# A change to a kernel

A Trainium2 kernel in raw Bass for eight cores. Each change is traced through the code before it is run; then its result is given, and at the end why.

## The inputs

From the reference program:

~~~python
kernel_name = 'mk_seq_postln_d1_jaxref_r4_c762b7'
~~~

The reference program's inputs, by name, type and shape, before any split over the cores:

~~~text
L0_attn_x: float32 [2, 2048, 256]
L0_attn_ln1_g: float32 [256]
L0_attn_ln1_b: float32 [256]
L0_attn_Wq: float32 [256, 1024]
L0_attn_Wk: float32 [256, 1024]
L0_attn_Wv: float32 [256, 1024]
L0_attn_Wo: float32 [1024, 256]
L0_attn_ln2_g: float32 [256]
L0_attn_ln2_b: float32 [256]
L0_attn_Wf1: float32 [256, 1024]
L0_attn_Wf2: float32 [1024, 256]
L0_ffn_q_w: float32 [256, 256]
L0_ffn_q_b: float32 [256]
L0_ffn_k_w: float32 [256, 128]
L0_ffn_k_b: float32 [128]
L0_ffn_v_w: float32 [256, 128]
L0_ffn_v_b: float32 [128]
L0_ffn_o_w: float32 [256, 256]
L0_ffn_o_b: float32 [256]
L0_ffn_router_w: float32 [256, 8]
L0_ffn_router_b: float32 [8]
L0_ffn_w1: float32 [8, 256, 512]
L0_ffn_b1: float32 [8, 512]
L0_ffn_w2: float32 [8, 512, 256]
L0_ffn_b2: float32 [8, 256]
~~~

## The kernel

This version passes the check below. Parts that the changes do not touch are left out, as marked.

~~~python
from contextlib import ExitStack
import concourse.bass as bass
from concourse import mybir
F32 = mybir.dt.float32
BF16 = mybir.dt.bfloat16
U32 = mybir.dt.uint32
F32R = mybir.dt.float32r
ACT = mybir.ActivationFunctionType
ALU = mybir.AluOpType
AX = mybir.AxisListType
P = 128
B, T, D = 2, 2048, 256
ST = 512
NT = ST // P
STEPS = T // ST
CORES = B * STEPS
DC = D // P
H = 16
DH = 64
PAIRS = H // 2
DF = 1024
FC = DF // P
LAT = D // 2
KPH = LAT // H
VW = KPH + 1
PARTS = 2
E = 8
EF = 2 * D
# ... lines 29 to 38 left out
        self.sem, self.n = sem, 0
# ... lines 40 to 42 left out
def linear_attention_stage(nc, a, scratch, x3_own):
    ctx = ExitStack()
    with ctx:
        def sb(name, shape, dt=F32):
            return ctx.enter_context(nc.sbuf_tensor(name, shape, dt))
        def bank(name):
            return ctx.enter_context(nc.psum_tensor(name, [P, 512], F32))
        def sem(name):
            return ctx.enter_context(nc.semaphore(name))
        wk, wq, wv = (sb(n, [P, 2, DC, H * DH], F32R) for n in ("wk", "wq", "wv"))
        wf1 = sb("wf1", [P, 2, DC, DF], F32R)
        wf2 = sb("wf2", [P, 2, FC, D], F32R)
        wo = sb("wo", [P, PAIRS, D])
        qw, kw, vw = (sb(n, [P, DC, LAT]) for n in ("qw", "kw", "vw"))
        ln1g, ln1b, ln2g, ln2b = (sb(n, [P, DC]) for n in ("ln1g", "ln1b", "ln2g", "ln2b"))
        qb, kb = sb("qb", [LAT, 1]), sb("kb", [LAT, 1])
        vb = sb("vb", [P, LAT])
# ... lines 60 to 63 left out
        x_norm = sb("x_norm", [P, NT, D])
        x = sb("x", [P, NT, D])
        xn = sb("xn", [P, NT, D])
        feat_parts = sb("feat_parts", [P, 2, DC, ST], F32R)
# ... lines 68 to 75 left out
        ex = sb("ex", [P, 2, ST])
        feat = ex
        qT = sb("qT", [P, PAIRS, ST])
        kT = sb("kT", [P, PAIRS, ST])
        work = sb("work", [P, 8, ST])
# ... lines 81 to 89 left out
        feat2_parts = sb("feat2_parts", [P, 2, DC, ST], F32R)
        hidden_parts = sb("hidden_parts", [P, 2, 2, ST], F32R)
        vt = sb("vt", [P, H, DH + 1])
        den = sb("den", [P, 2, 2, 4])
        state = sb("state", [P, PAIRS, 2, DH + 1])
        x1 = sb("x1", [P, NT, D])
        y = x1
        x3 = sb("x3", [P, NT, D])
        parts = [sb("parts", [P, PARTS, ST], F32R)[:, :, :], qT[:, 0:PARTS, :].bitcast(F32R)]
# ... lines 99 to 111 left out
        w_ld = sem("w_ld")
# ... lines 113 to 144 left out
        FFN = [bank[:, 0:D] for bank in (NUM[0], NUM[1], U, TR)]
# ... lines 146 to 154 left out
        def _(sp):
# ... lines 156 to 159 left out
            sp.dma_start(wo[:, :, :], by_chunk(a["L0_attn_Wo"])).then_inc(w_ld, 16)
            for dst, name in ((kw, "L0_ffn_k_w"), (vw, "L0_ffn_v_w")):
                sp.dma_start(dst[:, :, :], by_chunk(a[name])).then_inc(w_ld, 16)
            q_cols = by_chunk(a["L0_ffn_q_w"]).rearrange("p c (h d) -> p c h d", h=H)
            for c in range(DC):
                sp.dma_start(qw[:, c, :].rearrange("p (h d) -> p h d", h=H), q_cols[:, c, :, 0:KPH]).then_inc(w_ld, 16)
            def store_values(g):
                sp.wait_ge(v2_taken, g + 1)
                sp.dma_start(scratch["v"][:, g * NT:(g + 1) * NT, :], vst[:, :, :]).then_inc(v_stored, 16)
            sp.wait_ge(ones_made, 1)
            minus_ones = hidden_parts[:, :, :, :].rearrange("p a b s -> p (a b s)").bitcast(F32)
            sp.dma_start(scratch["k"][:, STACKED, :, :], minus_ones).then_inc(ones_stored, 16)
            sp.dma_start(scratch["q"][:, STACKED, :, :], minus_ones[:, 0:ST]).then_inc(ones_stored, 16)
            for g in range(STEPS + 1):
# ... lines 174 to 176 left out
                for j in range(STACKED):
                    if g < STEPS:
                        sp.dma_start(scratch["k"][:, j, :, g * ST:(g + 1) * ST], parts[0][:, K_ROWS[j], :].bitcast(F32)).then_inc(parts_stored, 16)
                    else:
                        sp.dma_start(scratch["q"][:, j, :, :], parts[1][:, Q_ROWS[j], :].bitcast(F32)).then_inc(parts_stored, 16)
# ... lines 182 to 186 left out
        def _(pool):
# ... lines 188 to 206 left out
            def split_late(i, w, name):
                src = by_chunk(a[name])
                n = w.shape[2] // 2
                for half in range(2):
                    rows = slice(half * n, half * n + n)
                    stage = x3[:, :, :].rearrange("p t d -> p (t d)").rearrange("p (c k) -> p c k", c=n)
                    pool.dma_start(stage, src[:, rows, :]).then_inc(late_ld, 16)
                    loaded.n += 16
                    pool.wait_ge(late_ld, loaded.n)
                    for k in range(2):
                        part = (slice(None), slice(k * 512, k * 512 + 512)) if n == 1 else (slice(2 * k, 2 * k + 2), slice(None))
                        high, low = (w[:, m, rows, :][:, part[0], part[1]] for m in range(2))
                        pool.tensor_copy(high, stage[:, part[0], part[1]]).then_inc(late_split[i], 1)
                        pool.wait_ge(late_split[i], 4 * half + 2 * k + 1)
                        pool.tensor_tensor(low, stage[:, part[0], part[1]], high, ALU.subtract).then_inc(late_split[i], 1)
# ... lines 222 to 228 left out
            def body(g, first, last):
# ... lines 230 to 239 left out
                root1(1, slice(0, NT - 1), 2 * g + 1)
                root1(1, slice(NT - 1, NT), 2 * g + 2)
# ... lines 242 to 250 left out
            root1(2, slice(0, NT - 1), STEPS)
            root1(2, slice(NT - 1, NT), STEPS + 1)
        W_ALL = 16 * 5
        @block.vector
        def _(v):
            own = Steps(dve)
            def split_input(i, half):
                w = (wk, wq)[i]
                cols = slice(512 * half, 512 * half + 512)
                v.wait_ge(in_ld[i], 16)
                for c in range(DC):
                    v.tensor_copy(w[:, 0, c, cols], staged(i)[:, c, cols]).then_inc(in_split[i], 1)
                v.wait_ge(in_split[i], 4 * half + 2)
                for c in range(DC):
                    v.tensor_tensor(w[:, 1, c, cols], staged(i)[:, c, cols], w[:, 0, c, cols],
                                    ALU.subtract).then_inc(in_split[i], 1)
            def split_feat(g, c):
# ... lines 268 to 272 left out
                v.tensor_tensor(feat_parts[:, 1, c, :], feat[:, c, :], feat_parts[:, 0, c, :], ALU.subtract).then_inc(feat_split, 1)
# ... lines 274 to 281 left out
            def normalise(k, g, src, dst):
                v.wait_ge(rstd_ready[k], g + 1)
                for t in range(NT):
                    v.tensor_scalar(dst[:, t, :], src(t), meanvar[:, t, 0:1], rstd[:, t:t + 1],
                                    ALU.subtract, ALU.mult).then_inc(norm_ready[k], 1)
            def statistics1(k, tiles, source, counts):
# ... lines 288 to 294 left out
                cols = slice(tiles[0], tiles[-1] + 1)
                v.tensor_scalar(var_eps1[:, cols], meanvar1[:, cols, 1], EPS_LN, None, ALU.add).then_inc(var_ready[k], 1)
            def residual_statistics(g, tiles):
                statistics1(1, tiles, u_taken, lambda t: g * U_USES + (3 * t + 3 if t < NT - 1 else U_USES))
            def normalise1(k, tiles, done):
                v.wait_ge(rstd_ready[k], done)
                for t in tiles:
                    v.tensor_scalar(x3[:, t, :], y_tile(t), meanvar1[:, t, 0:1], rstd1[:, t:t + 1],
                                    ALU.subtract, ALU.mult).then_inc(norm_ready[k], 1)
# ... lines 304 to 315 left out
            def update(g, ch, half, use):
                v.wait_ge(u_full, g * U_USES + use + 1)
                pairs = slice(4 * half, 4 * half + 4)
                for o in range(2):
                    rows = slice(o * DH, (o + 1) * DH)
                    add = v.tensor_tensor(state[rows, pairs, o, :], state[rows, pairs, o, :],
                                          U[rows, 0:4 * (DH + 1)].rearrange("p (i w) -> p i w", i=4), ALU.add)
# ... lines 323 to 337 left out
            def residual(g, ch, use):
# ... lines 339 to 341 left out
                v.tensor_tensor(x1[:, ch, :], U[:, 0:D], x[:, ch, :], ALU.add).then_inc(u_taken, 1)
            def next_values(g):
# ... lines 344 to 346 left out
                v.tensor_tensor(vst[:, :, :], V2[:, :].rearrange("p (t n) -> p t n", t=NT),
                                vb[:, :].rearrange("p (o n) -> p o n", o=1).broadcast_to([P, NT, LAT]), ALU.add).then_inc(v2_taken, 1)
            def split_first(g):
# ... lines 350 to 352 left out
                place = g // STEPS
                own.mark(v.tensor_copy(parts[place][:, 0, :], proj[:, place, :]))
            def split_others(g):
                place = g // STEPS
                v.wait_ge(dve, own.n)
                v.tensor_tensor(parts[place][:, 1, :], proj[:, place, :], parts[place][:, 0, :],
                                ALU.subtract).then_inc(parts_ready, 1)
# ... lines 360 to 368 left out
            def split_feat2(g):
                for c in range(DC):
# ... lines 371 to 373 left out
                    v.tensor_tensor(feat2_parts[:, 1, c, :], feat2[:, c, :], feat2_parts[:, 0, c, :],
                                    ALU.subtract).then_inc(feat2_split, 1)
            def split_hidden(g, j):
# ... lines 377 to 384 left out
                v.tensor_tensor(low, gelu[j % 3], high,
                                ALU.subtract).then_inc(hidden_split, 1)
# ... lines 387 to 505 left out
        def _(s):
# ... lines 507 to 509 left out
            s.dma_start(qb[:, :], a["L0_ffn_q_b"].rearrange("(h e d) -> h e d", h=H, e=2)[:, 0, :]
# ... lines 511 to 513 left out
            s.dma_start(vb[:, :], a["L0_ffn_v_b"].rearrange("(o n) -> o n", o=1).broadcast_to([P, LAT])).then_inc(small_ld, 16)
# ... lines 515 to 599 left out
        def _(pe):
# ... lines 601 to 654 left out
            def turn_keys(g, ch, half):
                if ch:
                    pe.wait_ge(o_taken, g * 8 + 2 * ch - 1 + half)
                elif half:
                    pe.wait_ge(keys_taken, g * 8 + 1)
                elif g:
                    pe.wait_ge(ffn_taken, g * NT)
                turn([kT[:, 4 * half + i, ch * P:(ch + 1) * P] for i in range(4)], keys_turned)
            def scores(g, ch, half):
# ... lines 664 to 667 left out
                for i in range(4):
                    pair = 4 * half + i
                    for o in range(2):
                        rows = slice(o * DH, (o + 1) * DH)
                        last = pe.matmul(KQ[o][:, i * P:(i + 1) * P], kT[rows, pair, ch * P:(ch + 1) * P],
                                         qT[rows, pair, ch * P:(ch + 1) * P], start=True, stop=True)
# ... lines 674 to 688 left out
            def output_pair(g, ch, half, i):
                n = 2 * ch + half
                if i == 0:
                    if n:
                        pe.wait_ge(o_ready, g * 8 + n)
                    elif g:
# ... lines 695 to 711 left out
            def turn_outputs(g, ch, half):
# ... lines 713 to 718 left out
                elif ch < NT - 1:
# ... lines 720 to 724 left out
            def attention_out(g, ch, use):
                free_update_bank(g, use)
                if g == 0 and ch == 0:
                    pe.wait_ge(w_ld, W_ALL)
                pe.wait_ge(o_taken, g * 8 + 2 * ch + 2)
                project(U[:, 0:D], lambda c: oT[:, c, :], lambda c: wo[:, c, :], u_full, PAIRS)
            def next_values(g):
                pe.wait_ge(norm_taken[2], g * DC + DC)
                for t in range(NT):
                    for c in range(DC):
                        last = pe.matmul(V2[:, t * LAT:(t + 1) * LAT], feat3[:, c, t * P:(t + 1) * P], vw[:, c, :],
# ... lines 736 to 744 left out
            def body(g, first, last):
# ... lines 746 to 783 left out
                state_update(g, NT - 1, 1, 3 * NT - 2)
                turn_outputs(g, NT - 1, 1)
                if not first:
                    next_keys(g - 1, g * 8 + 8)
                attention_out(g, NT - 1, 3 * NT - 1)
                if not last:
                    pe.wait_ge(v_taken, g * 8 + 8)
                    if not first:
                        pe.wait_ge(proj_taken, g)
                    for n in range(K_EARLY):
                        key_projection(g + 1, n)
                for c in range(DC):
                    turn_norm(1, g, c, x3)
                if last:
                    next_values(g - 1)
                if not last:
                    for n in range(K_EARLY, PAIRS):
                        key_projection(g + 1, n)
                def hidden(j):
                    if j == 0:
                        pe.wait_ge(feat2_split, g * DC + DC)
                        if first:
                            pe.wait_ge(late_split[1], 8)
                            pe.wait_ge(late_split[2], 8)
                    if j >= 4:
                        pe.wait_ge(hidden_ready, g * FC + j - 3)
                    elif last:
                        pe.wait_ge(proj_taken, g)
                        if j == 3:
                            pe.wait_ge(v2_taken, g)
                    else:
                        pe.wait_ge(k_phi, (g + 1) * PAIRS + PAIRS - 3 + j)
                    split_project(HIDDEN_BANKS[j % 4][:, :], lambda i, c: wf1[:, i, c, j * P:(j + 1) * P],
                                  lambda i, c: feat2_parts[:, i, c, :], hidden_full)
                def hidden_out(j):
                    pe.wait_ge(hidden_split, g * FC + j + 1)
                    if j == 0:
                        pe.wait_ge(o_ready, g * 8 + 8)
                        pe.wait_ge(u_taken, g * U_USES + U_USES)
                        pe.wait_ge(norm_taken[1], g * DC + DC)
                    for t in range(NT):
                        for k, (h, w) in enumerate(((0, 0), (0, 1), (1, 0))):
                            last_mm = pe.matmul(FFN[t], hidden_parts[:, j % 2, h, t * P:(t + 1) * P], wf2[:, w, j, :],
                                                start=(j == 0 and k == 0), stop=(j == FC - 1 and k == 2))
                        if j == FC - 1:
                            last_mm.then_inc(ffn_full, 1)
                    if j < FC - 1:
                        last_mm.then_inc(hidden_used, 1)
                for j in range(4):
                    hidden(j)
                for j in range(4, FC):
                    hidden_out(j - 4)
                    hidden(j)
                for j in range(FC - 4, FC):
                    hidden_out(j)
                    if j >= FC - 3 and j < FC - 1 and not last:
                        query_projection(g + 1, j - FC + 3)
            pe.wait_ge(made, 3)
            for c in range(DC):
                turn_norm(0, 0, c, xn)
            for n in range(PAIRS):
                if n % 4 == 0:
                    pe.wait_ge(in_split[0], n + 4)
                key_projection(0, n)
            pe.wait_ge(in_split[1], 8)
            pe.wait_ge(set_up, 2)
            for g in range(STEPS):
                body(g, g == 0, g == STEPS - 1)
            for c in range(DC):
                turn_norm(2, STEPS - 1, c, x3)
            pe.wait_ge(own_added, STEPS)
            for c in range(DC):
                turn_norm(3, 0, c, x3_own)
            next_keys(STEPS - 1, STEPS * 8)
            own_queries()
            next_values(STEPS - 1)
KEY_TILES = T // P
RG = 32
GROUPS = P // RG
UNITS = 2 * NT
# ... lines 864 to 877 stand in the diff
    turns = max(h - 1, 0) + (1 if h and u >= TURNED_AFTER else 0)
    sums = max(h - 3, 0) + (1 if h >= 3 and u >= SUMMED_AFTER else 0)
    return h * UNITS + u + turns + sums
def turn_slot(h):
    return raw_slot(h + 1, TURNED_AFTER) - 1 if h < H - 1 else raw_slot(H - 1, UNITS - 1) + 1
def sum_slot(h):
    return raw_slot(h + 3, SUMMED_AFTER) - 1 if h < H - 3 else turn_slot(H - 1) + 1 + h - (H - 3)
class ExpertConstants:
    def __init__(self, nc, ctx):
        def sb(name, shape, dt=F32):
            return ctx.enter_context(nc.sbuf_tensor(name, shape, dt))
        self.ow, self.rw = sb("ow", [P, D]), sb("rw", [P, DC, E])
        self.ob, self.b1 = sb("ob", [P, DC]), sb("b1", [P, E, EC])
        self.rb, self.b2 = sb("rb", [P, NT, E]), sb("b2", [E, D])
        self.ident = sb("c_ident", [P, P])
        self.iota_i, self.iota = sb("iota_i", [P, E], mybir.dt.int32), sb("iota", [P, E])
        self.minus_half = sb("c_minus_half", [P, 1])
        self.ao = sb("ao", [LAT, ST])
        self.ld = ctx.enter_context(nc.semaphore("c_ld"))
        self.made = ctx.enter_context(nc.semaphore("c_made"))
        self.LD = 16 * (5 + NT)
def load_expert_constants(sp, a, ec):
    sp.dma_start(ec.ow[:, :], a["L0_ffn_o_w"][0:LAT, :]).then_inc(ec.ld, 16)
    sp.dma_start(ec.rw[:, :, :], a["L0_ffn_router_w"].rearrange("(c p) e -> p c e", p=P)).then_inc(ec.ld, 16)
    sp.dma_start(ec.b2[:, :], a["L0_ffn_b2"]).then_inc(ec.ld, 16)
    sp.dma_start(ec.ob[:, :], a["L0_ffn_o_b"].rearrange("(c p) -> p c", p=P),
                 allow_slow_non_contiguous=True).then_inc(ec.ld, 16)
    sp.dma_start(ec.b1[:, :, :], a["L0_ffn_b1"].rearrange("e (j p) -> p e j", p=P),
                 allow_slow_non_contiguous=True).then_inc(ec.ld, 16)
    for t in range(NT):
        sp.dma_start(ec.rb[:, t, :], a["L0_ffn_router_b"].rearrange("(o n) -> o n", o=1).broadcast_to([P, E])).then_inc(ec.ld, 16)
def make_expert_constants(pool, ec):
    pool.iota(ec.iota_i[:, :], pattern=[[1, E]], base=0, channel_multiplier=0).then_inc(ec.made, 1)
    pool.wait_ge(ec.made, 3)
    pool.tensor_copy(ec.iota[:, :], ec.iota_i[:, :]).then_inc(ec.made, 1)
    pool.memset(ec.minus_half[:, :], -0.5).then_inc(ec.made, 1)
    pool.wait_ge(ec.made, 5)
    pool.wait_ge(ec.ld, ec.LD)
def softmax_attention_stage(nc, a, scratch, w1, w2, ec):
    ctx = ExitStack()
    with ctx:
        def sb(name, shape, dt=F32):
            return ctx.enter_context(nc.sbuf_tensor(name, shape, dt))
        def ps(name, shape, dt=F32):
            return ctx.enter_context(nc.psum_tensor(name, shape, dt))
# ... lines 923 to 940 stand in the diff
        AV = ps("av", [P, 512])
# ... lines 942 to 969 stand in the diff
                    for i in range(2):
# ... lines 971 to 999 stand in the diff
            pool.affine_select(out=ec.ident[:, :], in_=ec.ident[:, :], compare_op=ALU.not_equal, fill=1.0, base=0,
                               pattern=[[-1, P]], channel_multiplier=1).then_inc(ec.made, 1)
            pool.wait_ge(v_set, 1)
            pool.wait_ge(v_ld, 16)
            pool.tensor_copy(v_all[:, :, :, 0:KPH].rearrange("p c h d -> p (c h) d"),
                             v_in.rearrange("p c (h d) -> p (c h) d", d=KPH)).then_inc(v_set, 1)
            pool.memset(pick[:, :], 0.0).then_inc(picked, 1)
            for q in range(PARTIALS):
                pool.wait_ge(picked, q + 1)
                pool.affine_select(out=pick[:, :], in_=pick[:, :], compare_op=ALU.not_equal, fill=1.0, base=-q * VM,
# ... lines 1010 to 1021 stand in the diff
                    pool.wait_ge(shift_ld[h % 2], h // 2 * SHIFT_LD)
                high, low = (top_rows[:, h % 2, i, :] for i in range(2))
                pool.tensor_copy(high, top[:, h % 2, :]).then_inc(rows_high, 1)
                pool.wait_ge(rows_high, h + 1)
                pool.tensor_tensor(low, top[:, h % 2, :], high, ALU.subtract).then_inc(rows_ready, 1)
# ... lines 1027 to 1039 stand in the diff
                n = raw_slot(h, u)
                v.wait_ge(slot_full, n + 1)
                v.tensor_reduce(tops[:, h % 2, half, tile:tile + 1], S1[n % 2][:, :], axis=AX.X, op=ALU.max).then_inc(slot_taken, 1)
            def take_rows(h):
                n = turn_slot(h)
                if h >= 2:
                    v.wait_ge(rows_ready, h - 1)
                v.wait_ge(slot_full, n + 1)
                v.tensor_reduce(top[:, h % 2, :], S1[n % 2][0:NT, 0:2 * P].rearrange("t (f s) -> t s f", f=2),
                                axis=AX.X, op=ALU.max).then_inc(slot_taken, 1)
            def take_sums(h):
                n = sum_slot(h)
                v.wait_ge(slot_full, n + 1)
                v.tensor_copy(sums[:, h, :, :], S1[n % 2][:, 0:NT * VW].rearrange("p (t w) -> p t w", t=NT)).then_inc(slot_taken, 1)
            def weigh_outputs(heads, count, done):
                v.wait_ge(slot_taken, sum_slot(heads.stop - 1) + 1)
                v.reciprocal(shares[:, heads, :, :], sums[:, heads, :, KPH:VW]).then_inc(shares_ready, 1)
                v.wait_ge(shares_ready, done)
                v.tensor_tensor(ao_rows[:, :, heads, :].rearrange("p t h d -> p h t d"), sums[:, heads, :, 0:KPH],
                                shares[:, heads, :, :].broadcast_to([P, count, NT, KPH]), ALU.mult).then_inc(ao_ready, 1)
            for h in range(H):
                for u in range(UNITS):
                    if h and u == TURNED_AFTER:
                        take_rows(h - 1)
                    if h >= 3 and u == SUMMED_AFTER:
                        take_sums(h - 3)
                    maxima(h, u)
# ... lines 1067 to 1073 stand in the diff
            v.wait_ge(ao_turned, 1)
            v.tensor_copy(ec.ao[:, :], AO_TURNED[:, :]).then_inc(av_clear, 1)
            v.wait_ge(av_clear, 2)
        @block.scalar
        def _(s):
            def take_output(h):
                s.wait_ge(av_quad, (h + 1) * QUADS)
                if h >= 2:
                    s.wait_ge(slot_full, sum_slot(h - 2) + 1)
# ... lines 1083 to 1088 stand in the diff
                if r % KEY_TILES == 2 and r >= KEY_TILES:
                    take_output(r // KEY_TILES - 1)
            take_output(H - 1)
        @block.tensor
        def _(pe):
            def free_slot(n):
                if n >= 2:
                    pe.wait_ge(slot_taken, n - 1)
                return S1[n % 2]
            def raw(h, u):
                tile, half = divmod(u, 2)
                if u == 0:
                    pe.wait_ge(stack_ld[h], STACK_LD)
                into = free_slot(raw_slot(h, u))
                for part in range(2):
# ... lines 1104 to 1110 stand in the diff
                into = free_slot(turn_slot(h))
                if h == 0:
                    pe.wait_ge(ec.made, 2)
                for half in range(2):
                    last = pe.transpose(into[0:NT, half * P:(half + 1) * P], tops[:, h % 2, half, :], ec.ident[:, :])
                last.then_inc(slot_full, 1)
            def sum_parts(h):
                pe.wait_ge(av_taken, h + 1)
                into = free_slot(sum_slot(h))
                if h == 0:
                    pe.wait_ge(picked, PARTIALS + 1)
                for t in range(NT):
                    last = pe.matmul(into[:, t * VW:(t + 1) * VW], av_out[:, h % 2, t * P:(t + 1) * P], pick[:, :],
                                     start=True, stop=True)
                last.then_inc(slot_full, 1)
            def ahead(i):
                h, u = divmod(i, UNITS)
                if h < H:
                    raw(h, u)
                if 1 <= h <= H and u == TURNED_AFTER - 1:
                    turn_tops(h - 1)
                if 3 <= h <= H + 1 and u == SUMMED_AFTER - 1:
                    sum_parts(h - 3)
            def shifted(r):
# ... lines 1135 to 1147 stand in the diff
                if k == 0:
                    pe.wait_ge(av_clear, 1)
                    pe.wait_ge(v_set, 2)
                if quad == 0 and h:
                    pe.wait_ge(av_taken, h)
# ... lines 1153 to 1159 stand in the diff
                ahead(i)
            shifted(0)
            shifted(1)
            for k in range(H * QUADS):
                at = k * PARTIALS
                shifted(at + 2)
                ahead(LEAD + 2 * k)
                shifted(at + 3)
                if k:
                    weigh(k - 1)
                shifted(at + 4)
# ... lines 1171 to 1176 stand in the diff
                last = pe.transpose(AO_TURNED[:, t * P:(t + 1) * P], ao_rows[:, t, :, :].rearrange("p h d -> p (h d)"), ec.ident[:, :])
            last.then_inc(ao_turned, 1)
def experts_stage(nc, scratch, ec, x3, w1, w2, out):
    ctx = ExitStack()
    with ctx:
        def sb(name, shape, dt=F32):
            return ctx.enter_context(nc.sbuf_tensor(name, shape, dt))
        def bank(name):
            return ctx.enter_context(nc.psum_tensor(name, [P, 512], F32))
        def sem(name):
            return ctx.enter_context(nc.semaphore(name))
        ow, rw, ob, b1, rb, b2 = ec.ow, ec.rw, ec.ob, ec.b1, ec.rb, ec.b2
        ident, iota, minus_half = ec.ident, ec.iota, ec.minus_half
        aoT = ec.ao
        moe, res = sb("moe", [P, NT, D]), sb("res", [P, NT, D])
        mlaT = sb("mlaT", [P, DC, ST])
        mla_parts = sb("mla_parts", [P, 2, DC, ST], F32R)
        logits = sb("logits", [P, NT, E])
        probs = sb("probs", [P, NT, E])
        small = sb("small", [P, NT])
        weight_sum = sb("weight_sum", [P, NT])
        best = sb("best", [P, NT, 8])
        best_at = sb("best_at", [P, NT, 8], U32)
        at_f = sb("at_f", [P, NT, 2])
        weight = sb("weight", [P, NT, 2])
        chosen = sb("chosen", [P, 2, NT, E])
        comb = sb("comb", [P, NT, E])
        combT = sb("combT", [E, ST])
        gelu = sb("gelu", [P, 2, ST])
        h1 = sb("h1", [P, 2, 2, EC, ST], F32R)
        stats = sb("c_stats", [P, NT, 6])
        meanvar = sb("c_meanvar", [P, NT, 2])
        var_eps, rstd = sb("c_var_eps", [P, NT]), sb("c_rstd", [P, NT])
        A = [bank("h1_0"), bank("h1_1")]
        H2 = [bank(f"h2_{t}") for t in range(NT)]
        R, CT = bank("router"), bank("comb_ps")
        out_stored = sem("out_stored")
        acc_full, acc_taken = sem("c_acc_full"), sem("c_acc_taken")
        mla_split = sem("mla_split")
        h1_split = sem("h1_split")
        h2_full, h2_taken = sem("h2_full"), sem("h2_taken")
        logits_full, logits_ready, exp_ready, comb_ready = (sem(n) for n in ("logits_full", "logits_ready", "c_exp", "comb_ready"))
        combT_full, combT_ready = sem("combT_full"), sem("combT_ready")
        var_ready, rstd_ready, res_ready = sem("c_var"), sem("c_rstd_ready"), sem("res_ready")
        dve = sem("c_dve")
        A_USES, H2_USES = DC + E * EC, (E + 1) * NT
        BIAS_AT = 3
        def h2_use(e):
            return NT * (BIAS_AT if e is None else e + (e >= BIAS_AT))
        PRODUCTS = ((0, 0), (0, 1), (1, 0))
        block = ctx.enter_context(nc.Block())
        @block.gpsimd
        def _(pool):
            for t in range(NT):
                pool.wait_ge(var_ready, t + 1)
                pool.tensor_tensor(rstd[:, t:t + 1], var_eps[:, t:t + 1], minus_half[:, :], ALU.pow).then_inc(rstd_ready, 1)
        @block.sync
        def _(sp):
            outs = out.rearrange("(n p) d -> p n d", p=P)
            for t in range(NT):
                sp.wait_ge(res_ready, t + 1)
                sp.dma_start(outs[:, t, :], res[:, t, :]).then_inc(out_stored, 16)
            sp.wait_ge(out_stored, 16 * NT)
        @block.vector
        def _(v):
            own = Steps(dve)
            def step(instruction):
                own.mark(instruction)
                v.wait_ge(dve, own.n)
            def by_expert(column):
                return column.rearrange("p (t o) -> p t o", o=1).broadcast_to([P, NT, E])
            def split(high, low, src, done):
                step(v.tensor_copy(high, src))
                v.tensor_tensor(low, src, high, ALU.subtract).then_inc(done, 1)
            def split_mla():
                for c in range(DC):
                    v.wait_ge(acc_taken, c + 1)
                    split(mla_parts[:, 0, c, :], mla_parts[:, 1, c, :], mlaT[:, c, :], mla_split)
            def split_hidden(e, j):
                v.wait_ge(acc_taken, DC + e * EC + j + 1)
# ... lines 1257 to 1259 left out
            def route():
                v.wait_ge(logits_full, 1)
                step(v.tensor_tensor(logits[:, :, :], R[:, 0:NT * E].rearrange("p (t e) -> p t e", t=NT), rb[:, :, :], ALU.add))
                step(v.tensor_reduce(small[:, :], logits[:, :, :], axis=AX.X, op=ALU.max))
                v.tensor_tensor(logits[:, :, :], logits[:, :, :], by_expert(small[:, :]), ALU.subtract).then_inc(logits_ready, 1)
# ... lines 1265 to 1291 left out
            def combine_tile(e, t):
# ... lines 1293 to 1296 left out
                if e is None:
                    i = v.tensor_tensor(moe[:, t, :], H2[t][:, 0:D], moe[:, t, :], ALU.add)
                elif e == 0:
                    i = v.tensor_scalar(moe[:, t, :], H2[t][:, 0:D], comb[:, t, 0:1], None, ALU.mult)
                else:
                    i = v.scalar_tensor_tensor(moe[:, t, :], H2[t][:, 0:D], comb[:, t, e:e + 1], moe[:, t, :],
# ... lines 1303 to 1314 left out
            def normalise(t):
                v.wait_ge(rstd_ready, t + 1)
                v.tensor_scalar(res[:, t, :], res[:, t, :], meanvar[:, t, 0:1], rstd[:, t:t + 1],
                                ALU.subtract, ALU.mult).then_inc(res_ready, 1)
# ... lines 1319 to 1321 left out
            for e in range(E):
                for j in range(EC):
                    split_hidden(e, j)
                if e == BIAS_AT - 1:
                    v.wait_ge(combT_full, 1)
                    v.tensor_copy(combT[:, :], CT[0:E, :]).then_inc(combT_ready, 1)
# ... lines 1328 to 1332 left out
            for t in range(NT):
                combine_tile(E - 1, t)
# ... lines 1335 to 1339 left out
        def _(s):
# ... lines 1341 to 1345 left out
            for e in range(E):
# ... lines 1347 to 1353 left out
        def _(pe):
            def front():
# ... lines 1356 to 1358 left out
                for t in range(NT):
                    for c in range(DC):
                        last = pe.matmul(R[:, t * E:(t + 1) * E], mlaT[:, c, t * P:(t + 1) * P], rw[:, c, :],
# ... lines 1362 to 1376 left out
            def turn_weights():
                pe.wait_ge(comb_ready, 1)
                for t in range(NT):
                    last = pe.transpose(CT[0:E, t * P:(t + 1) * P], comb[:, t, :], ident[:, :])
                last.then_inc(combT_full, 1)
            def second_biases():
                pe.wait_ge(combT_ready, 1)
                for t in range(NT):
                    free_h2(h2_use(None) + t)
                    pe.matmul(H2[t][:, 0:D], combT[:, t * P:(t + 1) * P], b2[:, :], start=True, stop=True).then_inc(h2_full, 1)
            def expert_out(e):
                pe.wait_ge(h1_split, (e + 1) * EC)
                for t in range(NT):
                    free_h2(h2_use(e) + t)
                    for j in range(EC):
                        for i, (h, w) in enumerate(PRODUCTS):
                            last = pe.matmul(H2[t][:, 0:D], h1[:, e % 2, h, j, t * P:(t + 1) * P],
                                             w2[:, e, j // 2, w, (j % 2) * D:(j % 2 + 1) * D],
# ... lines 1395 to 1398 left out
            for e in range(1, E):
# ... lines 1400 to 1405 left out
            expert_out(E - 1)
def post_ln_block(nc, a, out):
    scratch = {
        "k": nc.dram_tensor("k_parts", [H, STACKED + 1, KPH, T], F32).ap(),
        "v": nc.dram_tensor("v_scratch", [P, T // P, LAT], F32).ap(),
        "q": nc.dram_tensor("q_parts", [H, STACKED + 1, KPH, ST], F32).ap(),
    }
    with nc.sbuf_tensor("x3_own", [P, NT, D], F32) as x3_own:
        linear_attention_stage(nc, a, scratch, x3_own)
        with (
            nc.sbuf_tensor("w1", [P, E, DC, 2, EF], F32R) as w1,
            nc.sbuf_tensor("w2", [P, E, 2, 2, EF], F32R) as w2,
            ExitStack() as small,
        ):
            ec = ExpertConstants(nc, small)
            softmax_attention_stage(nc, a, scratch, w1, w2, ec)
            experts_stage(nc, scratch, ec, x3_own, w1, w2, out)
# ... lines 1423 to 1425 left out
def kernel(**inputs):
# ... lines 1427 to 1433 left out
    aps["L0_attn_x"] = nc.dram_tensor("in_x", [T, D], F32, kind="ExternalInput").ap()
    aps["own_step"] = nc.dram_tensor("in_own_step", [P, STEPS], F32, kind="ExternalInput").ap()
    out = nc.dram_tensor("out", [ST, D], F32, kind="ExternalOutput").ap()
# ... lines 1437 to 1439 left out
    for core in range(CORES):
        batch, step = divmod(core, STEPS)
# ... lines 1442 to 1445 left out
    return np.concatenate([r.results[core]["out"] for core in range(CORES)]).reshape(B, T, D)
~~~

## The check

Each version is built for the chip and then run in the instruction-level simulator with its race detector on. The run must end, and the outputs must be finite and agree with the reference within bounds. A version can fail by a data race, a semaphore race, a deadlock, NaN or inf, wrong values, a read of memory that it has not written, or a refusal by the build. The simulator fills memory that was never written with NaN and refuses most reads of bytes that still belong to an earlier tile.

## Change 1, to the kernel above

~~~diff
--- before.py
+++ after.py
@@ -864,14 +864,16 @@
 VM = 32
 PARTIALS = P // VM
 QUADS = KEY_TILES // PARTIALS
-SETS = 4
+SETS = 3
 FOUR = 4
-PT = 10
+PT = 8
+W_SLOTS = 3
+W_PER_HEAD = 3
 SHIFT_BANKS = 3
 K_ROWS, Q_ROWS = (0, 1, 0), (0, 0, 1)
 STACKED = len(K_ROWS)
 RAW_ROWS = STACKED * KPH
-LEAD = UNITS + 6
+LEAD = UNITS + 4
 TURNED_AFTER = 2
 SUMMED_AFTER = 6
 def raw_slot(h, u):
@@ -923,18 +925,18 @@
         def sem(name):
             return ctx.enter_context(nc.semaphore(name))
         qs = sb("qs", [P, SETS, ST], F32R)
-        ks = sb("ks", [P, SETS, ST], F32R)
+        ks = sb("ks", [P, SETS, T], F32R)
         v_all = sb("v_all", [P, KEY_TILES, H, VW])
-        w_in = sb("w_in", [P, 2, FOUR, 512])
-        v_in = w_in[:, 1, :, :].rearrange("p i (c n) -> p (i c) n", n=LAT)
+        w_in = sb("w_in", [P, W_SLOTS, 512])
         pt = sb("pt", [P, PT, ST])
+        v_in = pt[:, PT - FOUR:PT, :].rearrange("p i (c n) -> p (i c) n", n=LAT)
         tops = sb("tops", [P, 2, 2, NT])
         top = sb("top", [NT, 2, P])
         top_rows = sb("top_rows", [NT, 2, 2, P], F32R)
         av_out = sb("av_out", [P, 2, ST])
         pick = sb("pick", [P, VW])
         sums = sb("sums", [P, H, NT, VW])
-        ao_rows = w_in[:, (E - 2) % 2, 0, :].rearrange("p (t h d) -> p t h d", t=NT, h=H)
+        ao_rows = w_in[:, 0, :].rearrange("p (t h d) -> p t h d", t=NT, h=H)
         shares = sb("shares", [P, H, NT, 1])
         S1 = [ps(f"raw{i}", [P, 1024]) for i in range(2)]
         S2 = [ps(f"shifted{i}", [P, 512]) for i in range(SHIFT_BANKS)]
@@ -942,28 +944,32 @@
         AO_TURNED = S2[0]
         stack_ld = [sem(f"stack_ld{h}") for h in range(H)]
         shift_ld = [sem(f"shift_ld{i}") for i in range(2)]
-        w_ld = [sem(f"b_w_ld{i}") for i in range(2)]
+        w_ld = [sem(f"b_w_ld{i}") for i in range(W_SLOTS)]
         w_split = sem("w_split")
         picked, av_clear = sem("picked"), sem("av_clear")
         v_ld, v_set = sem("v_ld"), sem("v_set")
+        k_clear = sem("k_clear")
         slot_full, slot_taken = sem("slot_full"), sem("slot_taken")
         rows_high, rows_ready = sem("rows_high"), sem("rows_ready")
         shifted_full, exp_done = sem("shifted_full"), sem("exp_done")
         av_quad, av_taken = sem("av_quad"), sem("av_taken")
         shares_ready, ao_ready, ao_turned = sem("shares_ready"), sem("ao_ready"), sem("ao_turned")
         block = ctx.enter_context(nc.Block())
-        STACK_LD = 16 * 2
+        STACK_LD = 16 * (1 + GROUPS)
         SHIFT_LD = 16 * 2 * GROUPS
-        UNIT_SPLITS = 2 * FOUR
         @block.sync
         def _(sp):
             def load_stack(h):
                 if h >= SETS:
                     sp.wait_ge(shifted_full, (h - SETS + 1) * KEY_TILES)
+                else:
+                    sp.wait_ge(k_clear, h + 1)
                 sp.dma_start(qs[:, h % SETS, :].bitcast(F32), scratch["q"][h].rearrange("j d s -> (j d) s")
                              .rearrange("(o r) s -> o r s", o=1).broadcast_to([GROUPS, RG, ST])).then_inc(stack_ld[h], 16)
-                sp.dma_start(ks[:, h % SETS, :].bitcast(F32), scratch["k"][h].rearrange("j d (g s) -> g (j d) s", g=GROUPS))\
-                  .then_inc(stack_ld[h], 16)
+                for g in range(GROUPS):
+                    cols = slice(g * ST, (g + 1) * ST)
+                    sp.dma_start(ks[g * RG:(g + 1) * RG, h % SETS, cols].bitcast(F32),
+                                 scratch["k"][h].rearrange("j d t -> (j d) t")[:, cols]).then_inc(stack_ld[h], 16)
             def load_shift(h):
                 sp.wait_ge(rows_ready, h + 1)
                 for g in range(GROUPS):
@@ -971,29 +977,38 @@
                         row = g * RG + RAW_ROWS + i
                         sp.dma_start(qs[row:row + 1, h % SETS, :].rearrange("o (t s) -> o t s", s=P).bitcast(F32),
                                      top_rows[:, h % 2, i, :].bitcast(F32)).then_inc(shift_ld[h % 2], 16)
-            def load_weights(e):
-                if e >= 2:
-                    sp.wait_ge(w_split, (e - 1) * UNIT_SPLITS)
-                elif e == 1:
-                    sp.wait_ge(v_set, 2)
-                sp.dma_start(w_in[:, e % 2, 0:2, :], a["L0_ffn_w1"][e].rearrange("(c p) n -> p c n", p=P)).then_inc(w_ld[e % 2], 16)
-                sp.dma_start(w_in[:, e % 2, 2:4, :].rearrange("p i (j d) -> p (i j) d", d=D),
-                             a["L0_ffn_w2"][e].rearrange("(j p) d -> p j d", p=P)).then_inc(w_ld[e % 2], 16)
+            def load_weights(n):
+                if n >= W_SLOTS:
+                    sp.wait_ge(w_split, (n - W_SLOTS + 1) * 2)
+                e, u = divmod(n, FOUR)
+                place = w_in[:, n % W_SLOTS, :]
+                if u < 2:
+                    sp.dma_start(place, a["L0_ffn_w1"][e][u * P:(u + 1) * P, :]).then_inc(w_ld[n % W_SLOTS], 16)
+                else:
+                    sp.dma_start(place.rearrange("p (j d) -> p j d", d=D),
+                                 a["L0_ffn_w2"][e].rearrange("(j p) d -> p j d", p=P)[:, 2 * (u - 2):2 * (u - 1), :]).then_inc(w_ld[n % W_SLOTS], 16)
             load_stack(0)
+            sp.wait_ge(stack_ld[0], STACK_LD)
+            load_stack(1)
             sp.dma_start(v_in, scratch["v"]).then_inc(v_ld, 16)
-            for h in range(1, SETS):
+            for h in range(2, SETS):
                 load_stack(h)
-            load_weights(0)
+            for n in range(W_SLOTS):
+                load_weights(n)
             load_expert_constants(sp, a, ec)
-            load_weights(1)
+            n = W_SLOTS
             for h in range(H):
                 load_shift(h)
                 if h + SETS - 1 < H and h:
                     load_stack(h + SETS - 1)
-                if h >= 2 and h % 2 == 0 and h // 2 + 1 < E:
-                    load_weights(h // 2 + 1)
+                while n < min(E * FOUR, W_PER_HEAD * (h + 2)):
+                    load_weights(n)
+                    n += 1
         @block.gpsimd
         def _(pool):
+            for i in range(1, SETS):
+                pool.wait_ge(k_clear, i)
+                pool.memset(ks[:, i, :].bitcast(F32), 0.0).then_inc(k_clear, 1)
             pool.memset(v_all[:, :, :, :], 1.0).then_inc(v_set, 1)
             pool.memset(ec.ident[:, :], 0.0).then_inc(ec.made, 1)
             pool.wait_ge(ec.made, 1)
@@ -1010,12 +1025,11 @@
                                    pattern=[[-1, VW]], channel_multiplier=1).then_inc(picked, 1)
             def split_weights(n):
                 e, u = divmod(n, FOUR)
-                if u == 0:
-                    pool.wait_ge(w_ld[e % 2], 32 * (e // 2 + 1))
+                pool.wait_ge(w_ld[n % W_SLOTS], 16 * (n // W_SLOTS + 1))
                 w = w1[:, e, u, :, :] if u < 2 else w2[:, e, u - 2, :, :]
-                pool.tensor_copy(w[:, 0, :], w_in[:, e % 2, u, :]).then_inc(w_split, 1)
+                pool.tensor_copy(w[:, 0, :], w_in[:, n % W_SLOTS, :]).then_inc(w_split, 1)
                 pool.wait_ge(w_split, n * 2 + 1)
-                pool.tensor_tensor(w[:, 1, :], w_in[:, e % 2, u, :], w[:, 0, :], ALU.subtract).then_inc(w_split, 1)
+                pool.tensor_tensor(w[:, 1, :], w_in[:, n % W_SLOTS, :], w[:, 0, :], ALU.subtract).then_inc(w_split, 1)
             def split_tops(h):
                 pool.wait_ge(slot_taken, turn_slot(h) + 1)
                 if h >= 2:
@@ -1027,13 +1041,14 @@
             done = 0
             for h in range(H):
                 split_tops(h)
-                upto = min(E * FOUR, (h + 1) * E * FOUR // (H - 1))
+                upto = min(E * FOUR, W_PER_HEAD * (h + 1))
                 for n in range(done, upto):
                     split_weights(n)
                 done = upto
             make_expert_constants(pool, ec)
         @block.vector
         def _(v):
+            v.memset(ks[:, 0, :].bitcast(F32), 0.0).then_inc(k_clear, 1)
             v.memset(AV[:, :], 0.0).then_inc(av_clear, 1)
             def maxima(h, u):
                 tile, half = divmod(u, 2)
@@ -1067,7 +1082,7 @@
             take_rows(H - 1)
             take_sums(H - 3)
             take_sums(H - 2)
-            v.wait_ge(w_split, (E - 1) * UNIT_SPLITS)
+            v.wait_ge(w_split, E * FOUR * 2)
             weigh_outputs(slice(0, H - 1), H - 1, 1)
             take_sums(H - 1)
             weigh_outputs(slice(H - 1, H), 1, 2)
@@ -1083,6 +1098,8 @@
                 s.activation(av_out[:, h % 2, :], AV[:, :], ACT.Copy).then_inc(av_taken, 1)
             for r in range(H * KEY_TILES):
                 s.wait_ge(shifted_full, r + 1)
+                if r == PT - FOUR:
+                    s.wait_ge(v_set, 2)
                 if r >= PT:
                     s.wait_ge(av_quad, (r - PT) // PARTIALS + 1)
                 s.activation(pt[:, r % PT, :], S2[r % SHIFT_BANKS][:, :], ACT.Exp, scale=KPH ** -0.5).then_inc(exp_done, 1)
@@ -1104,7 +1121,7 @@
                     g = 2 * half + part
                     rows = slice(g * RG, g * RG + RAW_ROWS)
                     last = pe.matmul(into[:, part * 512:(part + 1) * 512], qs[rows, h % SETS, tile * P:(tile + 1) * P],
-                                     ks[rows, h % SETS, :], start=True, stop=True)
+                                     ks[rows, h % SETS, g * ST:(g + 1) * ST], start=True, stop=True)
                 last.then_inc(slot_full, 1)
             def turn_tops(h):
                 pe.wait_ge(slot_taken, raw_slot(h, UNITS - 1) + 1)
@@ -1135,13 +1152,11 @@
                 if r >= H * KEY_TILES:
                     return
                 h, c = divmod(r, KEY_TILES)
-                i, g = divmod(c, GROUPS)
                 if c == 0:
                     pe.wait_ge(shift_ld[h % 2], (h // 2 + 1) * SHIFT_LD)
                 if r >= SHIFT_BANKS:
                     pe.wait_ge(exp_done, r - SHIFT_BANKS + 1)
-                rows = slice(g * RG, g * RG + RAW_ROWS + 2)
-                pe.matmul(S2[r % SHIFT_BANKS][:, :], ks[rows, h % SETS, i * P:(i + 1) * P], qs[rows, h % SETS, :],
+                pe.matmul(S2[r % SHIFT_BANKS][:, :], ks[:, h % SETS, c * P:(c + 1) * P], qs[:, h % SETS, :],
                           start=True, stop=True).then_inc(shifted_full, 1)
             def weigh(k):
                 h, quad = divmod(k, QUADS)
@@ -1153,7 +1168,7 @@
                 for q in range(PARTIALS):
                     r = k * PARTIALS + q
                     pe.wait_ge(exp_done, r + 1)
-                    last = pe.matmul(AV[q * VM:q * VM + VW, :], v_all[:, q * (T // GROUPS // P) + quad, h, :],
+                    last = pe.matmul(AV[q * VM:q * VM + VW, :], v_all[:, quad * PARTIALS + q, h, :],
                                      pt[:, r % PT, :], start=(quad == 0), stop=(quad == QUADS - 1))
                 last.then_inc(av_quad, 1)
             for i in range(LEAD):
@@ -1171,6 +1186,8 @@
                 ahead(LEAD + 2 * k + 1)
                 shifted(at + 5)
             weigh(H * QUADS - 1)
+            for i in range(LEAD + 2 * H * QUADS, (H + 1) * UNITS + SUMMED_AFTER):
+                ahead(i)
             sum_parts(H - 1)
             pe.wait_ge(ao_ready, 2)
             for t in range(NT):
~~~

### Trace

1. Hunks in order.
- Constants: `SETS` 4→3, `PT` 10→8, `LEAD` 14→12; new `W_SLOTS = 3`, `W_PER_HEAD = 3`.
- Buffers: `ks` becomes [P, 3, 2048], `w_in` [P, 3, 512], `v_in` moves into `pt[:, 4:8]`, `ao_rows` into `w_in[:, 0]`.
- Semaphores: `w_ld` is three, `k_clear` is new, `STACK_LD` is 80.
- SP: `load_stack` waits `k_clear` and writes four diagonal blocks; `load_weights(n)` works per unit.
- Pool: two memsets of `ks`, unit splits. Vector: a memset of `ks` slot 0, `w_split` wait 64.
- ScalarE: a `v_set` wait at r = 4.
- PE: `raw` column offset, `shifted` over 128 rows, new V index, a tail loop of `ahead`.

2. Space, bytes per partition. `ks` 8192→24576 (+16384); `qs` 8192→6144 (−2048); `w_in` 16384→6144 (−10240); `pt` 20480→16384 (−4096). The net is 0, so the stage needs exactly what it needed. Two semaphores are added; the Trainium skill gives 256 per core.

3. Do the zeros land before the blocks? Vector memsets slot 0, giving `k_clear` 1. Pool does `pool.wait_ge(k_clear, i)` for i = 1, memsets slot 1 (→2), waits 2, memsets slot 2 (→3). `load_stack(h)` waits `h + 1`: 1, 2, 3. Each value has one possible history. PE waits `stack_ld[h]` ≥ 80 = 16·(1+4), behind DMAs issued after those waits. For h ≥ 3 only the same diagonal blocks are rewritten, so off-diagonal zeros persist. The memsets are fp32 writes to SBUF, legal on both engines.

4. Does the 128-row contraction give the same scores? For tile c, the columns belong to group c//4; the other three groups hold zero. `qs` is fully written: four copies of 32 rows, since scratch has `STACKED + 1` = 4 blocks of 8. So 0 times finite is 0.
The old slice stopped at `RAW_ROWS + 2` = 26 rows of a group; now rows 26..31 enter as well. Both scratch tensors' fourth block is stored from `minus_ones`; the memset itself is left out, but the name and the −top use give −1. Rows 24 and 25 of `qs` are replaced by the top parts; rows 26..31 are −1 against −1, adding +6 to every score.

5. Is that +6 a wrong value? Every key and every query gets the same +6. With scale 8^-0.5 it multiplies each exponential by about e^2.12 ≈ 8.3. `v_all` has a column of ones (memset 1.0, only 0:KPH overwritten), so the same factor enters column 8 of `sums`. `reciprocal` of that column times the numerator cancels it. Exponentials stay near 8.3 at most: no overflow.

6. Key order. Old: tile g·4+i, with V index q·4+quad. New: c = quad·4+q on both sides. `raw` reads `g * ST:(g + 1) * ST` in rows of g, exactly where the block was loaded. Its 24 rows exclude the constants.

7. Slot reuse of `qs` and `ks`. `load_stack(h)` waits `shifted_full` ≥ 16(h−2), which is all of head h−3. The Trainium skill (TensorE) states that matmuls complete in program order, so the earlier raw reads are done too. Needed time: `raw(h+2, 0)` is index 8h+16 = 12+2k, so k = 4h+2. `load_stack(h+2)` needs `load_shift(h)` and 16h shifted; PE has already gone past `shifted(16h)`. No cycle. First trip: `raw(3,0)` at k = 6, when stack 3 needs rows of head 1 and 16 shifted matmuls, both met.

8. Smaller `LEAD`. `turn_tops(h)` is index 8h+9, at k = 4h−2; `shifted(16h)` is in k = 4h−1, still afterwards. `sum_parts(h)` is index 8h+29, at k = 4h+8; head h's last `weigh` is at k = 4h+4. ScalarE's `take_output(h)` needs `sum_parts(h-2)` at k = 4h, earlier than its own av_quad. The loop ends at index 12+127 = 139. Would index 141 (`sum_parts(14)`) be lost? The tail runs `range(140, 142)`, then `sum_parts(15)`. Slot order on vector is 13, 14, 15, matching.

9. `PT` = 8. At r = 4k+2 ScalarE waits `(4k-6)//4 + 1` = k−1, supplied by `weigh(k-2)`, issued an iteration before. `shifted(4k+5)` needs exp_done 4k+3, hence that same wait. At r = 242, `take_output(14)` waits 60; PE issues `weigh(59)` at k = 60 after needing only exp_done 241 for `shifted(243)` and 240 for the weigh. It proceeds.

10. `v_in` inside `pt`. Four slots of 512 give 16×128. The DMA raises `v_ld`, pool copies and makes `v_set` 2. ScalarE's r = 0..3 use slots 0..3; `if r == PT - FOUR` waits 2 before slot 4. A SP load of V comes after `load_stack(1)`, which needs only `k_clear` 2, raised before pool waits for V. That closes.

11. Weight units. `load_weights(n)` waits `(n - 2) * 2`: unit n−3 fully split, so each `w_ld` has one DMA outstanding and the wait `16 * (n // 3 + 1)` is exact. SP at head h loads up to 3h+5, needing 3h+3 units split; pool gives exactly 3(h+1) after `split_tops(h)`. Those units, 3h..3h+2, were loaded at head h−1. At h = 0: 0..2 preloaded, 3..5 wait 2, 4, 6. Last: 32 units at h = 10 on pool, h = 9 on SP. Could SP block `load_shift(h+1)` for ever? Its waits need pool past `split_tops(h)` and head h−1 shifted, neither depending on what SP issues at head h+1. Slices: `w1` rows u·128, `w2` j 0:2 and 2:4, same layout as before.

12. `ao_rows` overlays slot 0. Vector waits `w_split` 64, every unit read, before `weigh_outputs`. The former `v_set` wait in `load_weights(1)` went with `v_in`, whose bytes are no longer in `w_in`.

13. The printed lines leave no failure. The riskiest new access is the full-row `shifted` read of `ks`, including zero blocks and rows 26..31; the `k_clear` waits before `load_stack` and the normalising by the ones column close it. The new memsets at stage start rely on the boundary before the Block, as SP's first loads there do. A pass is expected.

Verdict before the run: it passes the check (chance of passing: 87 in 100).

### Result

The version passed the check. It also gave the right result on a Trainium2 chip.

## Why change 1 passed

A near version deadlocked:

~~~text
DeadlockException: Deadlock detected!
simulate(): machine quiescent with 15 timeline(s) still parked — deadlock:
  Core 0: SP waits for PL, PL waits for SP.
  Core 0: SP is stuck at I-5359 (DMACopy, kernel.py:978): rows_ready (Sem206) is 2 and must be >= 3. PL I-5678 (TensorTensor, kernel.py:1040) would add 1, but comes 4 instructions after I-5671, where PL is stuck; 13 more instructions would add to it.
  Core
~~~

From that version to this one:

~~~diff
--- before.py
+++ after.py
@@ -1002,5 +1002,5 @@
                 if h + SETS - 1 < H and h:
                     load_stack(h + SETS - 1)
-                while n < min(E * FOUR, W_PER_HEAD * (h + 1) - 1):
+                while n < min(E * FOUR, W_PER_HEAD * (h + 2)):
                     load_weights(n)
                     n += 1
@@ -1187,4 +1187,6 @@
                 shifted(at + 5)
             weigh(H * QUADS - 1)
+            for i in range(LEAD + 2 * H * QUADS, (H + 1) * UNITS + SUMMED_AFTER):
+                ahead(i)
             sum_parts(H - 1)
             pe.wait_ge(ao_ready, 2)
~~~

The easiest place to break is the pair of SP and Pool, each in order and each feeding the other. At head h, Pool runs `split_tops(h)`, then splits units up to 3h+2. Those units must be loaded before SP reaches `load_shift(h+1)`, because that waits `rows_ready` for h+2, which Pool gives only after finishing head h's splits. The bound `W_PER_HEAD * (h + 2)` loads through 3h+5 at head h, so head h's own units arrived one head earlier.

The near version had `W_PER_HEAD * (h + 1) - 1`. At h = 0 it loads nothing beyond units 0 to 2. At h = 1 it loads 3 and 4, then SP goes to `load_shift(2)` and needs `rows_ready` 3. Pool at h = 1 must split 3, 4 and 5, and unit 5 would be loaded only after that SP wait. The message says the same: `rows_ready` is 2, must be 3, and its next increment comes after I-5671. The 13 later increments are heads 3 to 15. That I-5671 waits on `w_ld` for unit 5 is likely; the message is cut off before naming it.

The deciding rule comes from the code: each queue's waits block what follows, so a load may not stand behind a wait that needs its split. The message confirms the cycle. The near version was not run on a chip.

The trace in hindsight. The forecast was right. Step 11 decided the place where the near version broke: it found that SP loads up to 3h+5 at head h, that units 3h to 3h+2 were loaded at head h−1, and that Pool can therefore finish them. Steps 7 to 9 closed the other cycles between PE, SP and ScalarE with counts that recompute correctly.

Step 4 rested on the left-out memset for the value −1, and said so; step 5 built its +6 on it. The pass settles that the extra rows did not spoil the output, though it does not show their value. Step 13 named the full-row read as the riskiest access; the near run shows the load-ahead bound was at least as delicate.

To carry over. When weight loads are cut into smaller units and spread over a loop shared by two in-order queues, write down for each head which unit the consumer finishes and which the loader has issued. Check that every unit needed before the consumer's next signal is issued before the loader waits for that signal.
